# A change to a kernel

A Trainium2 kernel in raw Bass. Each change is traced through the code before it is run; then its result is given, and at the end why.

## The inputs

From the reference program:

~~~python
kernel_name = 'mk_audio_tower_d1_tok_audfeat512_r4_466a31'
~~~

The reference program's inputs, by name, type and shape:

~~~text
x: float32 [8, 750, 128]
L0_tok_W1: float32 [128, 512]
L0_tok_b1: float32 [512]
L0_tok_W2: float32 [512, 512]
L0_tok_b2: float32 [512]
L0_tok_W3: float32 [512, 1]
L0_tok_b3: float32 [1]
L0_attn_norm_w: float32 [1, 1, 128]
L0_attn_w_qkv: float32 [128, 1536]
L0_attn_mem_kv: float32 [2, 8, 64, 8]
L0_attn_w_out: float32 [512, 128]
L0_attn_b_out: float32 [128]
L0_attn_out_norm_w: float32 [1, 1, 128]
L0_ffn_switch_w: float32 [16, 128]
L0_ffn_switch_b: float32 [16]
L0_ffn_expert_w: float32 [16, 128, 128]
L0_ffn_expert_b: float32 [16, 128]
~~~

## The kernel

This version passes the check below. Parts that the changes do not touch are left out, as marked.

~~~python
from contextlib import ExitStack
import numpy as np
import concourse.bass as bass
from concourse import mybir
F32 = mybir.dt.float32
F32R = mybir.dt.float32r
BF16 = mybir.dt.bfloat16
U32 = mybir.dt.uint32
I32 = mybir.dt.int32
ALU = mybir.AluOpType
ACT = mybir.ActivationFunctionType
AX = mybir.AxisListType
class Counted:
    def __init__(self, sem, per):
        self.sem, self.per = sem, per
    def count(self, b, k):
        return b * self.per + k
def after(eng, counted, b, k):
    eng.wait_ge(counted.sem, counted.count(b, k))
def audio_tower(nc, x, W1, b1, W2, b2, W3, b3, norm_w, w_qkv, mem_kv, w_out, b_out, out_norm_w,
                switch_w, switch_b, expert_w, expert_b, out):
    B, T, C = x.shape
    H = W1.shape[1]
    G = T // 2
    TP = 125
    TJ, GJ = T // TP, G // TP
# ... lines 27 to 29 left out
    HEADS, D = mem_kv.shape[1], mem_kv.shape[2]
# ... lines 31 to 33 left out
    NK = G + NM
    KEYS = [slice(a, min(a + 128, NK)) for a in range(0, NK, 128)]
    TOKS = [slice(a, min(a + 128, G)) for a in range(0, G, 128)]
    KJ = len(KEYS)
    MEM = G - TOKS[-1].start
    E = switch_w.shape[0]
    CAP = int(1.2 * B * G / E)
    SLOT_ROWS = B - 2
    N = SLOT_ROWS * G
    TS = 120
    ROOM = 2 * TS
    SLOTS = E * ROOM
    EPS = 1e-5
    ROOT_C = float(C) ** 0.5
# ... lines 48 to 53 stand in the diff
        def counted(name, per):
            return Counted(ctx.enter_context(nc.semaphore(name)), per)
        def sem(name):
            return ctx.enter_context(nc.semaphore(name))
        slot_x = nc.dram_tensor("slot_x", [SLOTS + N, C], F32, kind="Internal").ap()
        slot_y = nc.dram_tensor("slot_y", [SLOTS, C], F32, kind="Internal").ap()
        psA = [ctx.enter_context(nc.psum_tensor(f"psA{i}", [128, 512], F32)) for i in range(2)]
        psB = [ctx.enter_context(nc.psum_tensor(f"psB{i}", [128, 512], F32)) for i in range(2)]
        psC = [ctx.enter_context(nc.psum_tensor(f"psC{i}", [128, 512], F32)) for i in range(4)]
# ... lines 63 to 68 left out
        neg_g = sb("neg_g", [TP, G])
# ... lines 70 to 94 left out
        part32 = sb("part32", [64, TS], F32R)
        ebs = sb("ebs", [E, C])
        zero = eb_parts[0:TS].bitcast(F32).rearrange("p (e c) -> p e c", e=E)
# ... lines 98 to 113 left out
        A = sb("A", [TP, TJ, G])
# ... lines 115 to 120 left out
        xh = sb("xh", [C, G + 1], F32R); xl = sb("xl", [C, G + 1], F32R)
# ... lines 122 to 145 left out
        xfT = sb("xfT", [C, G])
# ... lines 147 to 166 left out
        sx_a = ewf[0:TS]
        sx_b = h2b[0:TS].rearrange("p k n -> p (k n)").rearrange("p (e c) -> p e c", e=E)
        ya = h1[0:TS].rearrange("p k i t -> p (k i t)")[:, 0:E * C].rearrange("p (e c) -> p e c", e=E)
        yb = A[0:TS].rearrange("p j g -> p (j g)")[:, 0:E * C].rearrange("p (e c) -> p e c", e=E)
# ... lines 171 to 181 left out
        last_only = [t[:, i * G:(i + 1) * G] for t in wide for i in range(t.shape[1] // G)][0:E]
        ring = [t[:].rearrange("p j c -> p (j c)")[:, i * G:(i + 1) * G] for t in (xt_all, xs_all, dx_all) for i in range(2)] + [b2_all[:, 0:G], W3_all[:, 0:G]]
        only = {PRIOR: [ring[e % RING] for e in range(E)], LAST: last_only}
        rmw = osq
        ohT = {PRIOR: neg_g[0:E, :], LAST: kT[0:E, 0, 0:G]}
# ... lines 187 to 214 left out
        c_m = counted("c_m", 1); c_rk = counted("c_rk", 1); c_ms = counted("c_ms", 1)
        c_fin = counted("c_fin", 1); c_o = counted("c_o", 1); c_ss = counted("c_ss", 3); c_rs2 = counted("c_rs2", 1); c_ro = counted("c_ro", 2)
        c_on = counted("c_on", 3); c_h2 = counted("c_h2", 1)
        c_bn2 = counted("c_bn2", 3); c_mv2 = counted("c_mv2", 1); c_var2 = counted("c_var2", 1); c_rs3 = counted("c_rs3", 1); c_xf = counted("c_xf", 1)
        c_xft = counted("c_xft", 1); c_xfc = counted("c_xfc", 1); c_lg = counted("c_lg", 1); c_lb = counted("c_lb", 1)
        c_mx = counted("c_mx", 1); c_eq = counted("c_eq", 2); c_rm = counted("c_rm", 1); c_oh = counted("c_oh", 1)
        c_ls = counted("c_ls", 1); c_le = counted("c_le", 1); c_sume = counted("c_sume", 1); c_rp = counted("c_rp", 1)
        c_cnt = counted("c_cnt", 4); c_pos = counted("c_pos", 1); c_pp = counted("c_pp", 2)
        c_keep = counted("c_keep", 1); c_idx = counted("c_idx", 9); c_sct = counted("c_sct", 48)
        c_ck = counted("c_ck", 2); c_base = counted("c_base", 3)
        s_sx = [sem(f"s_sx{i}") for i in range(2)]
        s_ebh = sem("s_ebh"); s_ebl = sem("s_ebl")
        s_ext = sem("s_ext"); s_exc = sem("s_exc"); s_ey = sem("s_ey"); s_ya = sem("s_ya"); s_yb = sem("s_yb")
        s_yst = sem("s_yst"); s_yg = [sem(f"s_yg{b}") for b in range(SLOT_ROWS)]
        s_res = sem("s_res"); s_out = sem("s_out")
        s_rmw = {b: sem(f"s_rmw{b}") for b in (PRIOR, LAST)}; s_rmt = {b: sem(f"s_rmt{b}") for b in (PRIOR, LAST)}
        s_only = {b: sem(f"s_only{b}") for b in (PRIOR, LAST)}; s_dense = {b: sem(f"s_dense{b}") for b in (PRIOR, LAST)}
        ROW_ORDER = [PRIOR, 0, 1, 2, LAST, 3, 4, 5]
        block = ctx.enter_context(nc.Block())
        def bank_xf(b):
            return psC[2] if row_is(b, LAST) else psA[1]
        def bank_lg(b):
            if row_is(b, PRIOR):
# ... lines 238 to 244 stand in the diff
            return psC[2] if row_is(b, LAST) else psA[1]
        def xf_turned(b):
            return W1f[:, 0:G] if row_is(b, LAST) else xfT[:]
        def row_is(b, row):
            return isinstance(b, int) and b == row
        def ends(b):
            return row_is(b, LAST - 1) or row_is(b, LAST)
        def bank_warp(b):
            return psA[0] if row_is(b, LAST) else psC[2]
        def bank_xn(b):
            return psA[1] if row_is(b, LAST) else psC[1]
        def bank_vq(b, j):
            return psC[1] if row_is(b, LAST) and j == 2 else psC[(2 + j) % 4]
        def bank_v(b, j):
            return psC[(0, 2, 3)[j]] if row_is(b, LAST) else bank_vq(b, j)
        def bank_k(b, p):
            return psC[(0, 2, 3, 1)[p]] if row_is(b, LAST) else psC[(1 + p) % 4]
        def h2_slot(j):
            return j % 4
        def h2_before(j):
            return j + 4 if j < 2 else j
        def half_cols(j):
            c = (j % GJ) * TP
            return j // GJ, slice(c, c + TP)
        def before(b):
            return None if isinstance(b, int) and b == 0 else b - 1
        def has_next(m):
            return not isinstance(m, int) or m < LAST
        def pipeline(eng, step, ending, setup):
            def rows(i):
                return [b if 0 <= b < B else None for b in (i + 1, i, i - 1, i - 2)]
            step(*rows(-1))
            setup()
            for i in range(2):
                step(*rows(i))
            for i in range(2, B - 2):
                step(i + 1, i, i - 1, i - 2)
            step(*rows(B - 2))
            ending()
        @block.sync
        def _(sp):
            WIDE = TP // 16 * 16
            def load_tokens(b, prev):
                if prev is not None:
                    after(sp, c_xt, prev, 2)
                    after(sp, c_dx, prev, 1)
                for p in (slice(0, WIDE), slice(WIDE, TP)):
                    sp.dma_start(xt[p], x[bass.ds(b, 1)].rearrange("o (p j) c -> p (o j) c", j=TJ)[p]).then_inc(c_x.sem, 16)
            def load_next_tokens(b, prev):
                if prev is not None:
                    after(sp, c_dx, prev, 1)
                sp.dma_start(xs[0:TP - 1, 0, :],
                             x[bass.ds(b, 1)].rearrange("o (p j) c -> p (o j) c", j=TJ)[1:TP, 0, :]).then_inc(c_xs.sem, 16)
            load_tokens(0, None)
            sp.dma_start(W2f, W2.rearrange("(k p) n -> p k n", p=128)).then_inc(s_w2, 16)
            for dst, src in ((b2r, b2.partition_broadcast(TP)), (W3r, W3.rearrange("h o -> (o h)").partition_broadcast(TP))):
                sp.dma_start(dst, src).then_inc(s_w3, 16)
            sp.wait_ge(s_zero, 1)
# ... lines 303 to 305 left out
            for dst, src in ((b3r[:], b3.partition_broadcast(TP)),
# ... lines 307 to 314 left out
                sp.dma_start(dst, src, allow_slow_non_contiguous=True).then_inc(s_wr, 16)
            sp.wait_ge(s_zero, 2)
            for i in range(2):
                rows = SLOTS // 2
                sp.dma_start(slot_x[i * rows:(i + 1) * rows].rearrange("(p r) c -> p r c", p=TS), zero).then_inc(s_zfill, 16)
            for b in range(2, B):
                load_tokens(b, b - 1)
                load_next_tokens(b, b - 1)
                if b == 2:
                    sp.wait_ge(s_prepc, 6)
                    sp.dma_start(ewf[0:64].rearrange("p e c -> p (e c)"),
                                 expert_b.rearrange("e c -> (e c)").partition_broadcast(64)).then_inc(s_eb, 16)
            after(sp, c_sct, SLOT_ROWS - 1, 48)
            after(sp, c_z, LAST, TJ)
            sp.wait_ge(s_ebl, 2)
            for i in range(2):
                part = slot_x[i * 8 * ROOM:(i + 1) * 8 * ROOM].rearrange("(e s) c -> s e c", s=ROOM)
                sp.dma_start(sx_a[:, 8 * i:8 * i + 8, :], part[0:TS]).then_inc(s_sx[i], 16)
                sp.dma_start(sx_b[:, 8 * i:8 * i + 8, :], part[TS:ROOM]).then_inc(s_sx[i], 16)
            for i in range(4):
                part = slot_y[i * 4 * ROOM:(i + 1) * 4 * ROOM].rearrange("(e s) c -> s e c", s=ROOM)
                sp.wait_ge(s_ya, 2 * (i + 1))
                sp.dma_start(part[0:TS], ya[:, 4 * i:4 * i + 4, :]).then_inc(s_yst, 16)
                sp.wait_ge(s_yb, 2 * (i + 1))
                sp.dma_start(part[TS:ROOM], yb[:, 4 * i:4 * i + 4, :]).then_inc(s_yst, 16)
            for n, b in enumerate(ROW_ORDER):
                sp.wait_ge(s_res, n + 1)
                sp.dma_start(out[b].rearrange("(j p) c -> p j c", p=TP), yg[b]).then_inc(s_out, 16)
            sp.wait_ge(s_out, 16 * B)
        @block.gpsimd
        def _(pool):
            pool.memset(ident[:], 0.0).then_inc(s_csel, 1)
            pool.wait_ge(s_csel, 1)
            pool.affine_select(out=ident[:], in_=ident[:], compare_op=ALU.not_equal, fill=1.0, base=0,
                               pattern=[[-1, 128]], channel_multiplier=1).then_inc(s_ident, 1)
            pool.memset(xTh[:, :, HALF:HP].bitcast(F32), 0.0).then_inc(s_const, 1)
# ... lines 351 to 360 left out
            pool.iota(neg_g[:], pattern=[[-1, G]], base=0, channel_multiplier=0,
# ... lines 362 to 372 left out
            pool.memset(parts[:], 1.0 / G).then_inc(s_const, 1)
            pool.memset(cbd[:], 0.0).then_inc(s_const, 1)
            pool.memset(cnt[:], 0.0).then_inc(s_const, 1)
            pool.memset(xh[:, G:G + 1].bitcast(F32), 0.0).then_inc(s_const, 1)
            pool.memset(xl[:, G:G + 1].bitcast(F32), 0.0).then_inc(s_const, 1)
# ... lines 378 to 395 left out
            def norm2(b, prev):
                after(pool, c_ss, b, 3)
                if prev is not None:
                    after(pool, c_ro, prev, 1)
                pool.tensor_tensor(rs2[:, 0], ss[:], p_half, ALU.pow).then_inc(c_rs2.sem, 1)
# ... lines 401 to 414 left out
            def scatter(b, prev):
                pool.wait_ge(s_zfill, 32)
                after(pool, c_pp, b, 2)
# ... lines 418 to 434 left out
                pool.tensor_scalar(tok[:], tok[:], float(G), None, ALU.add).then_inc(c_idx.sem, 1)
# ... lines 436 to 441 left out
            def step(m, f, k, r):
                if f is not None:
                    sigmoid_pow(f, before(f))
                if r is not None:
                    scatter(r, before(r))
                if f is not None:
                    norm1(f, before(f))
                if k is not None:
                    norm2(k, before(k))
                if m is not None:
                    differences(m, before(m))
# ... lines 453 to 460 stand in the diff
            def ending():
                sigmoid_pow(LAST, PRIOR)
                scatter(PRIOR - 1, PRIOR - 2)
                norm1(LAST, PRIOR)
# ... lines 465 to 481 stand in the diff
            def copy(out_, in_):
                return nc.scalar.activation(out_, in_, ACT.Copy)
            def x_hi(b, prev, i):
                after(act, c_xt, b, i + 1)
                if prev is not None:
                    after(act, c_l1, prev, 8)
                copy(xTh[:, i, 0:HALF], psA[i][:, 0:HALF]).then_inc(c_xth.sem, 1)
            def gelu1(b, prev, i, k):
# ... lines 490 to 493 left out
                nc.scalar.activation(h1[:, k, i, :], psA[n % 2][:, 0:HP], ACT.Gelu, bias=b1c[:, k:k + 1]).then_inc(c_g1.sem, 1)
# ... lines 495 to 498 left out
            def take_h(b, prev):
# ... lines 500 to 503 left out
                copy(h[:].rearrange("p j c -> p (j c)"), bank_warp(b)[0:TP, 0:GJ * C]).then_inc(c_h.sem, 1)
            def xn_hi(b, prev):
# ... lines 506 to 508 left out
                copy(xh[:, 0:G], bank_xn(b)[:, 0:G]).then_inc(c_xh.sem, 1)
            def take_v(b, prev, j):
# ... lines 511 to 514 left out
                copy(v[0:n, j, :], bank_v(b, j)[0:n, :]).then_inc(c_vc.sem, 1)
# ... lines 516 to 525 left out
            def route_exp(b, prev):
                after(act, c_ls, b, 1)
                nc.scalar.activation(le[:].rearrange("p j e -> p (j e)"), le[:].rearrange("p j e -> p (j e)"),
                                     ACT.Exp).then_inc(c_le.sem, 1)
            def take_kt(b, prev, j):
# ... lines 531 to 534 left out
                copy(kT[0:n, j, :], psC[j][0:n, :]).then_inc(c_kta.sem, 1)
            def take_qt(b, prev, j):
                after(act, c_qt, b, j + 1)
                if prev is not None:
                    after(act, c_fin, prev, 1)
                copy(qT[:, j, :, :].rearrange("p a t -> p (a t)"), psC[j][:, 0:PAIRS * TP]).then_inc(c_qtc.sem, 1)
            def take_ctx(b, prev):
                after(act, c_ctx, b, 1)
                if prev is not None:
                    after(act, c_m, prev, 1)
                copy(cbd[D:128, :, D:128], psC[0][D:128, :].rearrange("p (a d) -> p a d", a=PAIRS)[:, :, D:128]).then_inc(c_cba.sem, 1)
                if ends(b):
                    copy(cbd[0:D, :, 0:D], psC[0][0:D, :].rearrange("p (a d) -> p a d", a=PAIRS)[:, :, 0:D]).then_inc(c_cbd.sem, 1)
            def take_xft(b, prev):
# ... lines 549 to 551 left out
                copy(xf_turned(b), bank_xf(b)[:, 0:G]).then_inc(c_xfc.sem, 1)
            def setup():
                act.wait_ge(s_prept, 1)
                copy(mvT[:], psC[0][0:NM, 0:HID]).then_inc(s_prepc, 1)
                act.wait_ge(s_prept, 2)
                copy(swT[:], psC[1][:, 0:E]).then_inc(s_prepc, 1)
                for i in range(4):
                    act.wait_ge(s_prept, 3 + i)
                    copy(ewT[:, 4 * i:4 * i + 4, :], psC[2 + i % 2][:].rearrange("p (e f) -> p e f", e=4)).then_inc(s_prepc, 1)
# ... lines 561 to 566 left out
            def upper_biases():
                act.wait_ge(s_eb, 16)
                act.wait_ge(s_zfill, 32)
                copy(eb_parts[0:64], ewf[0:64].rearrange("p e c -> p (e c)")).then_inc(s_ebh, 1)
            def take_tokens(p):
                act.wait_ge(s_ext, p + 1)
                if p == 0:
                    after(act, c_h1l, LAST, 2)
                if p >= 2:
                    act.wait_ge(s_ey, p - 1)
                copy(sxT[:, p % 2, :], psA[0][:, 0:2 * ROOM]).then_inc(s_exc, 1)
            def take_outputs(p):
                if p == 0:
                    after(act, c_h1l, LAST, 2)
                    after(act, c_warp, LAST, 1)
                act.wait_ge(s_ey, p + 1)
# ... lines 583 to 589 stand in the diff
                    gelu1(m, before(m), 0, 1)
                if f is not None:
                    gelu2(f, 5)
                if k is not None:
                    take_kt(k, before(k), 0)
                if m is not None:
                    gelu1(m, before(m), 0, 2)
                if k is not None:
                    take_kt(k, before(k), 1)
# ... lines 599 to 606 left out
                if k is not None:
                    for j in range(GJ):
                        take_qt(k, before(k), j)
                    take_ctx(k, before(k))
# ... lines 611 to 638 left out
                if k is not None:
                    route_exp(k, before(k))
                if m is not None:
                    gelu2(m, 4)
            def ending():
                f, k = LAST, PRIOR
# ... lines 645 to 648 left out
                take_ctx(k, before(k))
                for j in range(GJ):
                    take_qt(k, before(k), j)
# ... lines 652 to 658 left out
                take_outputs(0)
                take_tokens(2)
                key_exp(f, before(f), 0)
                take_xft(k, before(k))
                take_outputs(1)
                key_exp(f, before(f), 1)
                take_tokens(3)
                key_exp(f, before(f), 2)
                take_outputs(2)
                key_exp(f, before(f), 3)
                take_tokens(4)
# ... lines 670 to 688 stand in the diff
            act.dma_start(b1c[:], b1.rearrange("(k p) -> p k", p=128), allow_slow_non_contiguous=True).then_inc(s_b1, 16)
            for i in range(2):
                x_hi(0, None, i)
            act.wait_ge(s_b1, 16)
            pipeline(act, step, ending, setup)
        @block.tensor
        def _(pe):
            mm = nc.tensor.matmul
            def split(ps, wh, wl, mh, ml):
                mm(ps, wh, ml, start=True, stop=False)
                mm(ps, wl, mh, start=False, stop=False)
                return mm(ps, wh, mh, start=False, stop=True)
            def x_transposed(b, prev, i, k):
# ... lines 702 to 706 left out
                for j in range(GJ):
                    last = nc.tensor.transpose(psA[i][:, j * TP:(j + 1) * TP], xt[:, GJ * i + j, :], ident[0:TP, 0:TP])
                last.then_inc(c_xt.sem, 1)
            def layer1(b, prev, i, k):
# ... lines 711 to 717 left out
                split(psA[n % 2][:, 0:HP], W1h[:, w], W1l[:, w], xTh[:, i, :], xTl[:, i, :]).then_inc(c_l1.sem, 1)
            def layer2(b, prev, j):
# ... lines 720 to 727 left out
                ps = psB[j % 2][0:TP, :]
                for k in range(HK):
                    hi, lo = h1h[:, k, i, cols], h1l[:, k, i, cols]
                    mm(ps, lo, W2h[:, k, :], start=k == 0, stop=False)
                    mm(ps, hi, W2l[:, k, :], start=False, stop=False)
                    last = mm(ps, hi, W2h[:, k, :], start=False, stop=k == HK - 1)
                last.then_inc(c_l2.sem, 1)
            def sums(b, prev):
# ... lines 736 to 741 left out
                mm(psC[3][0:TP, 0:1], tri[:], pre[:, TJ - 1:TJ], start=True, stop=True)
                mm(psC[3][0:TP, 1:2], parts[:], pre[:, TJ - 1:TJ], start=True, stop=True).then_inc(c_cs.sem, 1)
            def warp(b, prev):
                after(pe, c_clip, b, 1)
                after(pe, c_dx, b, 1)
                if row_is(b, LAST):
# ... lines 748 to 756 left out
            def xn_transposed(b, prev):
                after(pe, c_xn, b, 1)
                if row_is(b, LAST):
                    after(pe, c_g1, b, 8)
                    after(pe, c_xfc, b - 2, 1)
                elif prev is not None:
                    after(pe, c_ms, prev, 1)
# ... lines 764 to 766 left out
            def values(b, prev, j):
# ... lines 768 to 770 left out
                if row_is(b, LAST):
# ... lines 772 to 779 left out
                ps = bank_v(b, j)[0:cols.stop - cols.start, :]
                split(ps, xh[:, cols], xl[:, cols], Wqh[:, w], Wql[:, w]).then_inc(c_v.sem, 1)
            def queries(b, prev, j):
                if not row_is(b, LAST):
# ... lines 784 to 789 left out
                else:
                    after(pe, c_ms, prev, 1)
                ps = bank_vq(b, j)[0:TP, :]
                cols, w = slice(j * TP, (j + 1) * TP), slice(0, HID)
                split(ps, xh[:, cols], xl[:, cols], Wqh[:, w], Wql[:, w]).then_inc(c_q.sem, 1)
            def keys(b, prev, p):
# ... lines 796 to 799 left out
                if row_is(b, LAST) and p == 0:
# ... lines 801 to 803 left out
                split(bank[:, 0:G + 1], Wqh[:, w], Wql[:, w], xh[:], xl[:])
                mm(bank[:, G:NK], ident[:], mkv[:, 0, p, :], start=True, stop=True).then_inc(c_k.sem, 1)
            def k_transposed(b, prev, j):
                after(pe, c_ke, b, 4)
                if row_is(b, LAST) and j != 1:
                    after(pe, c_vc, b, 1 if j == 0 else 2)
                if j == 1 and prev is not None and not row_is(b, LAST):
                    after(pe, c_pp, prev, 1)
                n = KEYS[j].stop - KEYS[j].start
                for p in range(PAIRS):
                    last = nc.tensor.transpose(psC[j][0:n, p * 128:(p + 1) * 128], ek[:, p, KEYS[j]], ident[:])
                last.then_inc(c_kt.sem, 1)
            def q_transposed(b, prev, j):
                after(pe, c_qn, b, 1)
                after(pe, c_kta, b, j + 1)
                if ends(b) and j == 0:
                    after(pe, c_cba, b, 1)
                    after(pe, c_cbd, b, 1)
                for p in range(PAIRS):
                    last = nc.tensor.transpose(psC[j][:, p * TP:(p + 1) * TP], q[:, j, p * 128:(p + 1) * 128],
                                               ident[0:TP, 0:TP])
                last.then_inc(c_qt.sem, 1)
            def context(b, prev):
# ... lines 827 to 830 left out
                if not ends(b):
                    after(pe, c_qtc, b, 1)
                for p in range(PAIRS):
                    d = slice(p * 128, (p + 1) * 128)
                    for j in range(KJ):
                        n = KEYS[j].stop - KEYS[j].start
                        last = mm(psC[0][:, d], v[0:n, j, d], kT[0:n, j, d], start=j == 0, stop=j == KJ - 1)
                last.then_inc(c_ctx.sem, 1)
            def fold(b, prev):
# ... lines 840 to 842 left out
                for p in range(PAIRS):
                    last = mm(psC[1][:, p * C:(p + 1) * C], cbd[:, p, :], wo[:, p, :], start=True, stop=True)
                last.then_inc(c_m.sem, 1)
            def attend(b, prev):
                after(pe, c_ms, b, 1)
                after(pe, c_qtc, b, 3)
                for j in range(GJ):
                    for p in range(PAIRS):
                        last = mm(psC[0][0:TP, j * C:(j + 1) * C], qT[:, j, p, :], m[:, p, :], start=p == 0, stop=p == PAIRS - 1)
                last.then_inc(c_fin.sem, 1)
            def xf_transposed(b, m):
# ... lines 854 to 856 left out
                if row_is(b, LAST):
                    after(pe, c_qtc, b, 3)
                if row_is(b, PRIOR):
# ... lines 860 to 863 left out
            def logits(b, m):
                after(pe, c_xfc, b, 1)
                if m is not None:
                    after(pe, c_g1, m, 7)
                if row_is(b, LAST):
                    after(pe, c_vc, b, KJ)
                for j in range(GJ):
                    last = mm(bank_lg(b)[0:TP, j * E:(j + 1) * E], xf_turned(b)[:, j * TP:(j + 1) * TP], swT[:], start=True, stop=True)
                last.then_inc(c_lg.sem, 1)
# ... lines 873 to 878 stand in the diff
                mm(ps, tri_b[:], oh[:].rearrange("p j e -> p (j e)"), start=True, stop=False)
                mm(ps, ones_b[:], cnt[:, 0:GJ, :].rearrange("p j e -> p (j e)"), start=False, stop=True).then_inc(c_pos.sem, 1)
            def setup():
                pe.wait_ge(s_wr, 16 * N_WR)
                for p in range(PAIRS):
                    last = nc.tensor.transpose(psC[0][0:NM, p * 128:(p + 1) * 128], mkv[:, 1, p, :], ident[:])
                last.then_inc(s_prept, 1)
                nc.tensor.transpose(psC[1][:, 0:E], swf[:], ident[0:E, 0:E]).then_inc(s_prept, 1)
                for i in range(4):
                    if i >= 2:
                        pe.wait_ge(s_prepc, 1 + i)
                    for k in range(4):
                        last = nc.tensor.transpose(psC[2 + i % 2][:, k * 128:(k + 1) * 128], ewf[:, 4 * i + k, :], ident[:])
# ... lines 892 to 897 left out
            def expert_tokens(p):
# ... lines 899 to 902 left out
                else:
                    pe.wait_ge(s_exc, p)
                for i in range(2):
                    nc.tensor.transpose(psA[0][:, i * ROOM:i * ROOM + TS], sx_a[:, 2 * p + i, :], ident[0:TS, 0:TS])
                    last = nc.tensor.transpose(psA[0][:, i * ROOM + TS:(i + 1) * ROOM], sx_b[:, 2 * p + i, :], ident[0:TS, 0:TS])
                last.then_inc(s_ext, 1)
            def expert_products(p):
                pe.wait_ge(s_exc, p + 1)
                if p == 0:
                    pe.wait_ge(s_ebl, 2)
                if p < 2:
                    after(pe, c_b2, LAST, TJ)
                else:
                    pe.wait_ge(s_ya, p - 1)
                    pe.wait_ge(s_yb, p - 1)
                ps, xT = psB[p % 2], sxT[:, p % 2, :]
                bias = eb_parts[0:64, 2 * p * C:2 * (p + 1) * C].unsqueeze(1).to_broadcast([64, 2, 2 * C])
                mm(ps[0:TS, :].rearrange("p (t n) -> p t n", t=2), part32[:], bias, start=True, stop=False)
                for i in range(2):
                    w = ewT[:, 2 * p + i, :]
                    mm(ps[0:TS, i * C:(i + 1) * C], xT[:, i * ROOM:i * ROOM + TS], w, start=False, stop=False)
                    last = mm(ps[0:TS, (2 + i) * C:(3 + i) * C], xT[:, i * ROOM + TS:(i + 1) * ROOM], w, start=False, stop=i == 1)
                last.then_inc(s_ey, 1)
            def chosen_on_rows(b):
                pe.wait_ge(s_rmw[b], 1)
                if b == PRIOR:
                    after(pe, c_xfc, b, 1)
                    after(pe, c_lb, b, 1)
                    after(pe, c_pp, b, 1)
                for j in range(GJ):
                    last = nc.tensor.transpose(bank_chosen(b)[:, j * TP:(j + 1) * TP], rmw[:, j, :], ident[0:TP, 0:TP])
                last.then_inc(s_rmt[b], 1)
            def dense_bias(b):
                if b == PRIOR:
                    pe.wait_ge(s_exc, E // 2)
                    pe.wait_ge(s_ya, E // 2)
# ... lines 939 to 945 stand in the diff
                    mm(banks_dense(b)[j][0:TP, 0:C], ohT[b][:, j * TP:(j + 1) * TP], ebs[:], start=True, stop=False)
            def dense(b, e):
                pe.wait_ge(s_only[b], e + 2)
                for j in range(GJ):
                    last = mm(banks_dense(b)[j][0:TP, 0:C], only[b][e][:, j * TP:(j + 1) * TP], ewT[:, e, :], start=False, stop=e == E - 1)
                last.then_inc(s_dense[b], 1)
            def step(m, f, k, r):
                if m is not None:
                    layer1(m, before(m), 0, 0)
# ... lines 955 to 967 left out
                if k is not None:
                    for j in range(GJ):
                        q_transposed(k, before(k), j)
# ... lines 971 to 1015 left out
                if k is not None:
                    positions(k, f)
            def ending():
                f, k = LAST, PRIOR
# ... lines 1020 to 1023 left out
                for j in range(GJ):
                    q_transposed(k, before(k), j)
# ... lines 1026 to 1038 left out
                xf_transposed(k, None)
                keys(f, before(f), 2)
                expert_products(2)
                expert_tokens(3)
                keys(f, before(f), 3)
                logits(k, None)
                expert_products(3)
                expert_tokens(4)
                for j in range(GJ):
# ... lines 1048 to 1082 stand in the diff
                x_transposed(0, None, i, None)
            pe.wait_ge(s_const, 2)
            pe.wait_ge(s_prep, 2)
            pipeline(pe, step, ending, setup)
        @block.vector
        def _(dve):
            vec = nc.vector
            def setup():
                dve.wait_ge(s_wr, 16 * N_WR)
# ... lines 1092 to 1099 left out
            def x_lo(b, prev, i):
# ... lines 1101 to 1103 left out
                vec.tensor_tensor(xTl[:, i, 0:HALF], psA[i][:, 0:HALF], xTh[:, i, 0:HALF], ALU.subtract).then_inc(c_xtl.sem, 1)
# ... lines 1105 to 1111 left out
            def bias2(b, prev, j):
# ... lines 1113 to 1117 left out
                vec.tensor_tensor(h2b[:, h2_slot(j), :], psB[j % 2][0:TP, :], b2r, ALU.add).then_inc(c_b2.sem, 1)
# ... lines 1119 to 1140 left out
            def lengths(b, prev):
                after(dve, c_cs, b, 1)
                vec.reciprocal(rt[:], psC[3][0:TP, 1:2]).then_inc(c_rt.sem, 1)
# ... lines 1144 to 1146 left out
                vec.tensor_scalar(cs[:], pre[:, 0:TJ], psC[3][0:TP, 0:1], rt[:, 0:1], ALU.add, ALU.mult).then_inc(c_csn.sem, 1)
            def warp_weights(b, prev):
# ... lines 1149 to 1155 left out
                vec.tensor_scalar(A[:, :, 0:G - 1], A[:, :, 0:G - 1], 1.0, None, ALU.min).then_inc(c_clip.sem, 1)
# ... lines 1157 to 1193 left out
            def xn_lo(b, prev):
                after(dve, c_xh, b, 1)
                vec.tensor_tensor(xl[:, 0:G], bank_xn(b)[:, 0:G], xh[:, 0:G], ALU.subtract).then_inc(c_xl.sem, 1)
            def query_max(b, prev, j):
                after(dve, c_q, b, j + 1)
                ps = bank_vq(b, j)[0:TP, :].rearrange("p (h d) -> p h d", h=HEADS)
                vec.tensor_reduce(qm[:, j, :], ps, AX.X, ALU.max).then_inc(c_qm.sem, 1)
# ... lines 1201 to 1203 left out
                vec.tensor_tensor(q[:, j, :].rearrange("p (h d) -> p h d", h=HEADS), ps,
# ... lines 1205 to 1222 left out
            def take_ctx(b, prev):
                after(dve, c_ctx, b, 1)
                if prev is not None:
                    after(dve, c_m, prev, 1)
                vec.tensor_copy(cbd[0:D, :, 0:D], psC[0][0:D, :].rearrange("p (a d) -> p a d", a=PAIRS)[:, :, 0:D]).then_inc(c_cbd.sem, 1)
            def key_sum(b, prev):
                after(dve, c_ke, b, 4)
                if prev is not None:
                    after(dve, c_ms, prev, 1)
                vec.reciprocal(rk[:], ksum[:]).then_inc(c_rk.sem, 1)
            def take_m(b, prev):
# ... lines 1234 to 1237 left out
                vec.tensor_tensor(m[:], psC[1][:].rearrange("p (a c) -> p a c", a=PAIRS),
                                  rk[:].unsqueeze(2).to_broadcast([128, PAIRS, C]), ALU.mult).then_inc(c_ms.sem, 1)
            def out_norm(b, prev):
# ... lines 1241 to 1243 left out
                vec.tensor_tensor(o[:], psC[0][0:TP, 0:GJ * C].rearrange("p (j c) -> p j c", j=GJ),
# ... lines 1245 to 1281 left out
            def normal2(b, prev):
                after(dve, c_mv2, b, 1)
                after(dve, c_rs3, b, 1)
                if prev is not None:
                    after(dve, c_xft, prev, 1)
                    if prev < SLOT_ROWS:
# ... lines 1288 to 1298 left out
            def route(b, prev):
# ... lines 1300 to 1311 left out
                if prev is not None and prev < SLOT_ROWS:
# ... lines 1313 to 1319 left out
            def place_in_expert(b, prev):
                after(dve, c_pos, b, 1)
                vec.tensor_tensor(pp[:], bank_pos(b)[0:TP, 0:GJ * E].rearrange("p (j e) -> p j e", j=GJ), oh[:], ALU.mult).then_inc(c_pp.sem, 1)
                after(dve, c_pp, b, 1)
                if prev is not None and prev < SLOT_ROWS:
                    after(dve, c_idx, prev, 2)
                vec.tensor_reduce(pos[:], pp[:], AX.X, ALU.add).then_inc(c_pp.sem, 1)
                after(dve, c_pp, b, 2)
                if prev is not None:
                    if prev < SLOT_ROWS:
# ... lines 1330 to 1337 left out
            def keep_base(b, prev):
                after(dve, c_rp, b, 1)
                after(dve, c_keep, b, 1)
                ckb = ck[:, bass.ds(b * GJ, GJ)]
                vec.tensor_tensor(ckb, keep[:], rp[:], ALU.mult).then_inc(c_ck.sem, 1)
                after(dve, c_ck, b, 1)
                vec.tensor_tensor(nk[:], rp[:], ckb, ALU.subtract).then_inc(c_ck.sem, 1)
                after(dve, c_ck, b, 2)
                for j in range(GJ):
                    vec.scalar_tensor_tensor(base[:, bass.ds(b * GJ + j, 1), :].rearrange("p o c -> p (o c)"), xf[:, j, :], nk[:, j:j + 1], h2[:, j, :],
                                             ALU.mult, ALU.add).then_inc(c_base.sem, 1)
            def x_lo_next(m):
                if has_next(m):
                    for i in range(2):
                        x_lo(m + 1, m, i)
            def spread_choice(b):
                after(dve, c_rm, b, 1)
                after(dve, c_h2, b, 1)
                vec.tensor_copy(rmw[:], rm[:].unsqueeze(2).to_broadcast([TP, GJ, C])).then_inc(s_rmw[b], 1)
            def lower_biases():
# ... lines 1358 to 1363 stand in the diff
                    after(dve, c_fin, b, 1)
                    after(dve, c_ctx, b, 1)
                    dve.wait_ge(s_ext, E // 2)
                    dve.wait_ge(s_ey, E // 2)
                else:
                    after(dve, c_clip, LAST, 1)
                    after(dve, c_warp, LAST, 1)
                    after(dve, c_xt, LAST, 2)
                    after(dve, c_z, LAST, TJ)
                vec.tensor_scalar(ohT[b], bank_chosen(b)[0:E, 0:G], rank_e[:, 0:1], None, ALU.is_equal).then_inc(s_only[b], 1)
                after(dve, c_xfc, b, 1)
            def own_tokens(b, e):
                if b == PRIOR and e >= RING:
                    dve.wait_ge(s_dense[b], e - RING + 1)
                vec.scalar_tensor_tensor(only[b][e], bank_chosen(b)[:, 0:G], float(E - e), xf_turned(b), ALU.is_equal, ALU.mult).then_inc(s_only[b], 1)
            def finish_row(b):
                if b < SLOT_ROWS:
                    dve.wait_ge(s_yg[b], 16 * GJ)
                    y = [yg[b][:, j, :] for j in range(GJ)]
                else:
                    dve.wait_ge(s_dense[b], E)
                    y = [ps[0:TP, 0:C] for ps in banks_dense(b)]
# ... lines 1386 to 1391 left out
            def step(m, f, k, r):
# ... lines 1393 to 1404 left out
                if k is not None:
                    take_ctx(k, before(k))
# ... lines 1407 to 1415 left out
                if r is not None:
                    probability(r, before(r))
                    keep_base(r, before(r))
# ... lines 1419 to 1465 left out
            def ending():
                f, k, r = LAST, PRIOR, PRIOR - 1
# ... lines 1468 to 1478 left out
                keep_base(r, before(r))
# ... lines 1480 to 1488 left out
                query_max(f, k, 1)
                query_max(f, k, 2)
                for p in range(PAIRS):
                    key_max(f, k, p)
                take_logits(k, r)
                route(k, r)
                spread_choice(k)
                keep_h(f, k)
# ... lines 1497 to 1531 stand in the diff
                for b in range(3, SLOT_ROWS):
                    finish_row(b)
            dve.wait_ge(s_w1, 16)
            vec.tensor_copy(W1h[:], W1f[:]).then_inc(s_prep, 1)
            dve.wait_ge(s_prep, 1)
            vec.tensor_tensor(W1l[:], W1f[:], W1h[:], ALU.subtract).then_inc(s_prep, 1)
            for i in range(2):
                x_lo(0, None, i)
            dve.wait_ge(s_w2, 16)
# ... lines 1541 to 1565 left out
~~~

## The check

Each version is built for the chip and then run in the instruction-level simulator with its race detector on. The run must end, and the outputs must be finite and agree with the reference within bounds. A version can fail by a data race, a semaphore race, a deadlock, NaN or inf, wrong values, a read of memory that it has not written, or a refusal by the build. The simulator fills memory that was never written with NaN and refuses most reads of bytes that still belong to an earlier tile. The race detector takes semaphore waits and drains, with what follows from them, as order. Queue order serves between TensorE's matmuls and transposes, except in the row-tile case below; on another engine it does not order a compute instruction's write after an earlier compute instruction's read, whatever the distance. It also counts as data races, when nothing orders them, two engines on one PSUM bank and 32-partition quadrant, reads included; two matmuls from different row tiles of one tiling mode into one bank and quadrant; and two Pool instructions in which different Q7 cores both read or both write the same 16 partitions, the cores being counted from each operand's start partition. A wait on an engine's compute instruction covers its earlier compute instructions. Most reads of SBUF or PSUM bytes last written under another tensor's name are refused, padding included.

## Change 1, to the kernel above

~~~diff
--- before.py
+++ after.py
@@ -48,6 +48,7 @@
     LAST = B - 1
     PRIOR = B - 2
     RING = 8
+    SHARED = 4
     with ExitStack() as ctx:
         def sb(name, shape, dt=F32):
             return ctx.enter_context(nc.sbuf_tensor(name, shape, dt))
@@ -238,7 +239,7 @@
                 return psA[1][:, G + 1:]
             return psC[3] if row_is(b, LAST) else psA[0]
         def bank_pos(b):
-            return psA[1][:, G + 1 + GJ * E:] if row_is(b, PRIOR) else psC[1]
+            return psA[1][:, G + 1 + GJ * E:] if ends(b) else psC[1]
         def banks_dense(b):
             return (psC[0], psC[1], psC[3]) if row_is(b, LAST) else (psA[0], psB[0], psB[1])
         def bank_chosen(b):
@@ -453,8 +454,8 @@
                 if k is not None:
                     norm3(k, before(k))
                     counts(k, before(k))
-            def fetch(b):
-                for j in range(GJ):
+            def fetch(b, first, end):
+                for j in range(first, end):
                     pool.indirect_dma_start(out=yg[b][:, j, :], out_offset=None, in_=slot_y,
                                             in_offset=bass.IndirectOffsetOnAxis(ap=idx_g[:, b * GJ + j:b * GJ + j + 1], axis=0),
                                             bounds_check=SLOTS - 1, oob_is_err=True).then_inc(s_yg[b], 16)
@@ -465,17 +466,17 @@
                 norm2(PRIOR, PRIOR - 1)
                 norm3(PRIOR, PRIOR - 1)
                 counts(PRIOR, PRIOR - 1)
+                norm2(LAST, PRIOR)
                 after(pool, c_idx, SLOT_ROWS - 1, 9)
                 pool.wait_ge(s_yst, 128)
-                fetch(0)
-                fetch(1)
-                norm2(LAST, PRIOR)
-                fetch(2)
+                fetch(0, 0, 2)
                 norm3(LAST, PRIOR)
-                fetch(3)
+                fetch(0, 2, GJ)
+                fetch(1, 0, GJ)
                 counts(LAST, PRIOR)
-                for b in range(4, SLOT_ROWS):
-                    fetch(b)
+                fetch(2, 0, GJ)
+                for b in range(3, SLOT_ROWS):
+                    fetch(b, 0, GJ)
             pipeline(pool, step, ending, lambda: pool.wait_ge(s_const, N_CONST))
         @block.scalar
         def _(act):
@@ -583,7 +584,8 @@
                 pair = slice(2 * p, 2 * p + 2)
                 ps = psB[p % 2][0:TS, :].rearrange("p (e c) -> p e c", c=C)
                 copy(ya[:, pair, :], ps[:, 0:2, :]).then_inc(s_ya, 1)
-                copy(yb[:, pair, :], ps[:, 2:4, :]).then_inc(s_yb, 1)
+                if p < SHARED:
+                    copy(yb[:, pair, :], ps[:, 2:4, :]).then_inc(s_yb, 1)
             def step(m, f, k, r):
                 if m is not None:
                     gelu1(m, before(m), 0, 0)
@@ -670,19 +672,19 @@
                 for j in range(GJ):
                     take_v(f, before(f), j)
                 take_outputs(3)
-                route_exp(k, before(k))
                 take_tokens(5)
                 for j in range(KJ):
                     take_kt(f, k, j)
+                route_exp(k, before(k))
                 take_outputs(4)
                 take_tokens(6)
                 take_outputs(5)
+                take_ctx(f, k)
                 take_tokens(7)
-                take_ctx(f, k)
                 take_outputs(6)
+                for j in range(GJ):
+                    take_qt(f, k, j)
                 take_outputs(7)
-                for j in range(GJ):
-                    take_qt(f, k, j)
                 take_xft(f, k)
                 route_exp(f, k)
             act.dma_start(W1f[:], W1).then_inc(s_w1, 16)
@@ -873,6 +875,8 @@
             def positions(b, f):
                 after(pe, c_oh, b, 1)
                 after(pe, c_cnt, b, 4)
+                if row_is(b, LAST):
+                    after(pe, c_pp, b - 1, 1)
                 if f is not None:
                     after(pe, c_ke, f, 1)
                 ps = bank_pos(b)[0:TP, 0:GJ * E]
@@ -939,7 +943,7 @@
                     pe.wait_ge(s_yb, E // 2)
                 else:
                     after(pe, c_o, LAST, 1)
-                    after(pe, c_pp, LAST, 1)
+                    after(pe, c_ms, LAST, 1)
                     after(pe, c_lb, LAST, 1)
                 pe.wait_ge(s_only[b], 1)
                 for j in range(GJ):
@@ -1048,35 +1052,35 @@
                     values(f, before(f), j)
                 expert_products(4)
                 expert_tokens(5)
+                positions(k, None)
                 for j in range(KJ):
                     k_transposed(f, k, j)
                 expert_products(5)
                 expert_tokens(6)
                 context(f, k)
-                positions(k, None)
+                chosen_on_rows(k)
                 expert_products(6)
                 expert_tokens(7)
+                for j in range(GJ):
+                    q_transposed(f, k, j)
                 expert_products(7)
-                chosen_on_rows(k)
-                for j in range(GJ):
-                    q_transposed(f, k, j)
                 fold(f, k)
                 dense_bias(k)
-                for e in range(3):
-                    dense(k, e)
                 attend(f, k)
-                for e in range(3, 11):
+                for e in range(11):
                     dense(k, e)
                 xf_transposed(f, None)
-                for e in range(11, 14):
-                    dense(k, e)
+                dense(k, 11)
+                dense(k, 12)
                 logits(f, None)
-                for e in range(14, E):
+                for e in range(13, E):
                     dense(k, e)
                 chosen_on_rows(f)
+                dense_bias(f)
+                for e in range(4):
+                    dense(f, e)
                 positions(f, None)
-                dense_bias(f)
-                for e in range(E):
+                for e in range(4, E):
                     dense(f, e)
             pe.wait_ge(s_ident, 1)
             for i in range(2):
@@ -1358,6 +1362,10 @@
                 vec.tensor_scalar(part32[:], ones[0:64, 0:TS], 1.0 / 32, None, ALU.mult).then_inc(s_ebl, 1)
                 dve.wait_ge(s_ebh, 1)
                 vec.tensor_tensor(eb_parts[32:64], ewf[32:64].rearrange("p e c -> p (e c)"), eb_parts[32:64], ALU.subtract).then_inc(s_ebl, 1)
+            def take_outputs(p):
+                dve.wait_ge(s_ey, p + 1)
+                ps = psB[p % 2][0:TS, :].rearrange("p (e c) -> p e c", c=C)
+                vec.tensor_copy(yb[:, 2 * p:2 * p + 2, :], ps[:, 2:4, :]).then_inc(s_yb, 1)
             def own_experts(b):
                 dve.wait_ge(s_rmt[b], 1)
                 if b == LAST:
@@ -1497,35 +1505,43 @@
                 key_sum(f, k)
                 query_sum(f, k)
                 query_norm(f, k)
+                take_outputs(4)
                 place_in_expert(k, r)
                 probability(k, r)
+                keep_base(k, r)
+                take_outputs(5)
                 own_experts(k)
-                for e in range(4):
+                for e in range(3):
                     own_tokens(k, e)
+                take_outputs(6)
+                for e in range(3, 6):
+                    own_tokens(k, e)
+                take_outputs(7)
                 take_m(f, k)
-                keep_base(k, r)
-                for e in range(4, 10):
+                for e in range(6, 8):
                     own_tokens(k, e)
                 out_norm(f, k)
-                for e in range(10, 12):
+                for e in range(8, 10):
                     own_tokens(k, e)
                 residual(f, k)
                 moments2(f, k)
-                for e in range(12, 14):
+                for e in range(10, 13):
                     own_tokens(k, e)
                 normal2(f, k)
-                for e in range(14, E):
+                for e in range(13, E):
                     own_tokens(k, e)
                 take_logits(f, k)
                 route(f, k)
                 spread_choice(f)
+                own_experts(f)
+                for e in range(8):
+                    own_tokens(f, e)
                 probability(f, k)
                 place_in_expert(f, k)
-                own_experts(f)
-                for e in range(E):
+                for e in range(8, E):
                     own_tokens(f, e)
+                keep_base(f, k)
                 finish_row(PRIOR)
-                keep_base(f, k)
                 for b in range(3):
                     finish_row(b)
                 finish_row(LAST)
~~~

### Trace

1. The diff, hunk by hunk.
- `SHARED = 4` is added.
- `bank_pos` for LAST moves from psC[1] to the tail of psA[1].
- Pool `fetch` takes a j range. `norm2(LAST)` moves ahead of the s_yst wait, and the fetches are split around norm3 and counts. Each s_yg still gets 3 increments.
- ACT `take_outputs(p)` copies `yb` only for p < 4.
- The ACT ending moves route_exp(k), take_ctx and take_qt.
- `positions(LAST)` gains a wait on c_pp of PRIOR.
- `dense_bias(LAST)` swaps c_pp for c_ms.
- The PE ending reorders positions, chosen_on_rows, q_transposed, attend and dense.
- DVE gains `take_outputs(p)`, which reads psB[p % 2], writes yb and increments s_yb.
- The DVE ending calls it for p = 4 to 7 and reorders own_tokens, keep_base, place_in_expert and the rest.

2. `bank_pos(LAST)`. With B = 8, LAST = 7 and PRIOR = 6, `ends(b)` holds for both. The start column is G+1+GJ*E. G = 375 follows from TP = 125 and GJ = 3, which fits `wide` and the three-way j loops. So the start is 376+48 = 424, and 48 more columns end at 472, inside 512. Is PRIOR's content read before LAST's matmul overwrites it? `after(pe, c_pp, b - 1, 1)` waits for the DVE multiply that reads it. `bank_chosen` and `bank_xf` for LAST are psC[2], so DVE reads of `bank_chosen` for LAST do not meet PE's writes to psA[1].

3. Fetch counts. For row 0, j = 0 and 1, then j = 2, give 3 increments of 16, or 48. `finish_row` waits 16*GJ = 48. Rows 1 to 5 use 0..GJ. The c_idx and s_yst waits still stand ahead of the first fetch. This part closes.

4. Number of s_yb increments. ACT gives 4 (p = 0..3) and DVE gives 4 (p = 4..7), so 8 in total. SP waits 2, 4, 6, 8, and dense_bias(PRIOR) waits E//2 = 8. The total is met. On engine legality, VectorE reads fp32 PSUM and writes fp32 SBUF with one input, which is allowed.

5. Does one s_yb value name one copy? The DVE call for p = 4 waits `s_ey >= 5`, the completion of expert_products(4). That PE block waits `s_exc >= 5`, `s_ya >= 3` and `s_yb >= 3`. On ACT, take_tokens(4) comes before take_outputs(3), so s_exc = 5 does not cover ACT's fourth yb copy. DVE's first increment can therefore land while s_yb is 3. SP's `s_yb >= 4` can then be met without the ACT copy of pair 3, and the preceding `s_ya >= 4` covers only the ya copy issued just before it. PE at products(5) is safe because `s_exc >= 6` follows ACT's take_outputs(3). The SP wait remains ambiguous on the printed lines.

6. PSUM access by the split copies, at p = 4. PE finishes psB[0] and s_ey becomes 5. ACT runs `act.wait_ge(s_ey, p + 1)` and then `copy(ya[:, pair, :], ps[:, 0:2, :])`, which reads psB[0], partitions 0..119, columns 0..255. DVE runs `dve.wait_ge(s_ey, p + 1)` and then `tensor_copy(yb..., ps[:, 2:4, :])`, which reads psB[0], partitions 0..119, columns 256..511. The columns differ, but the bank is the same, and so are all four quadrants. The Trainium skill's PSUM page states that ScalarE-read with VectorE-read on one bank × quadrant collides even at disjoint columns. The check counts this too.

7. Could another wait order the two readers for p = 4? Before take_outputs(4), ACT has take_outputs(3), take_tokens(5), take_kt for each j and route_exp(k).
- take_tokens(5) waits s_ext 6 and s_ey 4.
- take_kt follows k_transposed, which waits for c_ke, c_vc and, for LAST, no c_pp.
- route_exp(k) waits c_ls. The increment is in left-out lines; if it is in `route`, it precedes the DVE take_outputs(4) and so does not cover it.

In the other direction, DVE's work before its copy has no printed wait on s_ya or on s_exc beyond this point. A reading of c_ls in other left-out lines could alter p = 4 alone, so another pair is tried.

8. p = 5 on psB[1]. ACT reaches take_outputs(5) after take_outputs(4) and take_tokens(6), which waits `s_ext >= 7` and `s_ey >= 5`. PE issues expert_tokens(6) right after products(5), whose waits are s_exc 6, s_ya 4 and s_yb 4. None of these needs the DVE copy of pair 5, whose increment is the sixth. DVE's copy of pair 5 follows place_in_expert (c_pos), probability (c_le, via route_exp(k)) and keep_base, then waits s_ey 6. route_exp(k) is ahead of ACT's take_outputs(4), so it does not cover the later ACT copy of pair 5. The two reads of psB[1] are unordered in both directions.

9. p = 6 and 7. products(6) waits s_ya 5 and s_yb 5, and products(7) waits 6 and 6, so each overwrite follows both readers of the same bank's previous pair. The simultaneous reads within one pair stay unordered: for pair 6, ACT's preceding take_tokens(7) waits s_ext 8, after products(6), and this asks for s_yb 5 only. Pair 6's DVE copy follows own_tokens, with no wait on ACT's seventh ya copy.

10. `dense_bias(LAST)`. PE writes psC[0], psC[1] and psC[3]. positions no longer uses psC[1], so its last reader there is take_m (c_ms), which is the new wait. c_o covers psC[0] and c_lb covers the logits in psC[3]. This closes.

11. Weighing. The sharpest fault is the missing order between the ScalarE and VectorE reads of the same psB bank for p = 4 to 7, proved most firmly at pair 5. It holds whatever the timing, since the detector goes by order alone. The shared s_yb count in step 5 is a second fault, a semaphore race that could be reported instead. The bank conflict recurs on several pairs and is the expected first report.

Verdict before the run: it fails with a data race (chance of passing: 6 in 100).

### Result

The version failed with a semaphore race.

~~~text
SemaphoreRace: SP (I-132) waits for semaphore $212 s_yb >= 4, which can be met by Activation (I-1386) (incremented it to 4) and also by DVE (I-5839) (incremented it to 5): on hardware the wait may pass after either.
~~~

## Trying a fix

Step 5 found it: for SP I-132's `s_yb >= 4`, Activation I-1386 gives 4, while DVE I-5839 gives 5 unordered. DVE must wait for ACT's `ya` copy of the same pair, queued after pair 3; that also separates the bank reads of steps 6 to 9.

~~~diff
--- before.py
+++ after.py
@@ -1365,4 +1365,5 @@
             def take_outputs(p):
                 dve.wait_ge(s_ey, p + 1)
+                dve.wait_ge(s_ya, p + 1)
                 ps = psB[p % 2][0:TS, :].rearrange("p (e c) -> p e c", c=C)
                 vec.tensor_copy(yb[:, 2 * p:2 * p + 2, :], ps[:, 2:4, :]).then_inc(s_yb, 1)
~~~

From pair 4 on, `s_ya >= p + 1` follows ACT's fourth `s_yb` increment and its read of the same `psB` bank, so both faults close. The increment counts stay. The new risk is a deadlock: at each of the four calls ACT needs only earlier DVE work, including `s_yb >= 5` and `s_yb >= 6` through PE. The reordered ending rests partly on left-out lines, where another hidden fault remains possible. Chance of passing: 84 in 100.

The patched version passed the check.

The run confirms that one added line, a wait in each of DVE's four calls, lets the version pass; it was not run on a chip. For the count alone the wait in the first call would be enough, since DVE's later increments follow it; the other three order the bank reads. The patch cures the reported fault and puts DVE's read of each shared bank after ACT's. It gives up the overlap of these two reads but keeps the split of the copies from pair 4 on. No run tested the bank conflict alone, so it stays an argument from the printed waits.

## Why change 1 failed

The rule, from the message and the check, is that a wait must not be satisfiable by either of two unordered increments. An increment that the wait did not count is safe when it is ordered after the wait or after the increments that the wait counted. Before the change all `s_yb` increments came from ACT, in its own order.

A chip could be harmed: SP may store pair 3 of `yb` while ACT is still writing it, since `s_ya >= 4` covers only the preceding `ya` copy.

The trace in hindsight. Step 5 found the reported fault with the right lines and counts. Step 11 misranked it: "could be reported instead".

It preferred the bank conflict, "proved most firmly at pair 5", although step 7 had left pair 4 open. The semaphore fault was complete on printed lines and involves ACT's pair 3 and DVE's pair 4, both earlier than pair 5. Setting the two places in program order would have given a reason to name it first. Step 11 instead took the firmer-looking bank argument for the first report.

The second fault, in steps 6 to 9, rests on the printed waits and is a collision by the Trainium skill's PSUM page where the two reads overlap in time, but the message does not report it. The patched version does not have it: DVE's copy of a pair now waits for ACT's copy from the same bank, and `expert_products(p)` waits for both copies of pair p - 2.

To carry over. When part of a copy loop moves to a second engine but keeps the old counting semaphore, check for every waited value whether the other engine's increment can supply it in place of one that the wait counts, with no order between the two. If two faults stand, place them in program order before ranking them.
